# A change to a kernel

A Trainium2 kernel in Tile for eight cores. Each change is traced through the code before it is run; then its result is given, and at the end why.

## The inputs

From the reference program:

~~~python
kernel_name = 'mk_adaln_d1_jaxref_r4_a2eb44'
~~~

The reference program's inputs, by name, type and shape, before any split over the cores:

~~~text
L0_attn_x: bfloat16 [8, 1024, 256]
L0_attn_wq: bfloat16 [256, 256]
L0_attn_aq: bfloat16 [16, 256]
L0_attn_bq: bfloat16 [256, 16]
L0_attn_wk: bfloat16 [256, 256]
L0_attn_ak: bfloat16 [16, 256]
L0_attn_bk: bfloat16 [256, 16]
L0_attn_wv: bfloat16 [256, 256]
L0_attn_av: bfloat16 [16, 256]
L0_attn_bv: bfloat16 [256, 16]
L0_attn_wo: bfloat16 [256, 256]
L0_attn_ao: bfloat16 [16, 256]
L0_attn_bo: bfloat16 [256, 16]
L0_ffn_Wg: bfloat16 [4, 256]
L0_ffn_bg: bfloat16 [4]
L0_ffn_Wi: bfloat16 [1024, 256]
L0_ffn_Wo: bfloat16 [256, 1024]
L0_ffn_A: bfloat16 [4, 4, 256]
L0_ffn_B: bfloat16 [4, 1024, 4]
L0_c: bfloat16 [8, 256]
L0_wmod: bfloat16 [256, 1536]
~~~

## The kernel

This version passes the check below. Lines that stand in the diff are not repeated here, as marked.

~~~python
import numpy as np
import concourse.bass as bass
from concourse import mybir
BF = mybir.dt.bfloat16
F32 = mybir.dt.float32
ALU = mybir.AluOpType
AF = mybir.ActivationFunctionType
# ... lines 8 to 13 stand in the diff
    b = ("core_a", "core_b", "hbm")
    return {"L0_attn_x": (b, None, None), "L0_c": (b, None)}
def kernel(tc, ins, outs):
    nc = tc.nc
    out = outs[0]
    x = ins["L0_attn_x"]
    ctxs = []
    def pool(*a, **k):
        p = tc.tile_pool(*a, **k)
        ctxs.append(p)
        return p.__enter__()
    cst = pool(name="cst", bufs=1)
    big = pool(name="big", bufs=1)
# ... lines 27 to 42 stand in the diff
    Aall = cst.tile([128, 256], BF, name="Aall")
# ... lines 44 to 56 stand in the diff
    nc.sync.dma_start(out=WoS[:], in_=ins["L0_ffn_Wo"].rearrange("(t p) f -> p t f", p=128))
    GA = cst.tile([20, 256], BF, name="GA")
    nc.sync.dma_start(out=GA[0:4, :], in_=ins["L0_ffn_Wg"][:, :])
    nc.sync.dma_start(out=GA[4:20, :], in_=ins["L0_ffn_A"].rearrange("e r d -> (e r) d"))
    Bf = cst.tile([128, 4, 8, 4], BF, name="Bf")
    nc.sync.dma_start(out=Bf[:], in_=ins["L0_ffn_B"].rearrange("e (p j) r -> p e j r", j=8))
# ... lines 63 to 84 stand in the diff
    nc.vector.scalar_tensor_tensor(sl[:], th[:], 1.0, c2[:], ALU.add, ALU.mult)
    sl2 = cst.tile([2, 2, 128], BF, name="sl2")
    slf = cst.tile([2, 128], F32, name="slf")
    nc.vector.tensor_scalar(slf[:], sl[:], 0.5, None, ALU.mult)
    nc.vector.tensor_copy(sl2[:, 0, :], slf[:])
    nc.vector.tensor_tensor(sl2[:, 1, :], slf[:], sl2[:, 0, :], ALU.subtract)
    sT_ps = ps_m.tile([128, 4], BF, name="sT_ps", tag="m")
    for hl in range(2):
        nc.tensor.transpose(sT_ps[:, 2 * hl:2 * hl + 2], sl2[:, hl, :], ident[0:2, 0:2])
    sT = cst.tile([128, 2, 2], BF, name="sT")
    nc.vector.tensor_copy(sT[:], sT_ps[:].rearrange("p (a b) -> p a b", a=2))
# ... lines 96 to 102 stand in the diff
                    for hl in range(2):
# ... lines 104 to 120 stand in the diff
                nc.tensor.matmul(ps[:, dt, ot * 128:(ot + 1) * 128], lhsT=wraw[n][:, ot, dt * 128:(dt + 1) * 128],
                                 rhs=ident[:], start=(dt + ot == 0), stop=False)
            nc.tensor.matmul(ps[:, dt, :], lhsT=Aall[32 * i:32 * i + 16, dt * 128:(dt + 1) * 128],
# ... lines 124 to 236 stand in the diff
                    nc.tensor.matmul(gp[:, i, :], lhsT=srep[:, hl, k, :], rhs=wmod[:, k, j * 256:(j + 1) * 256],
# ... lines 238 to 261 stand in the diff
                for t in range(2):
# ... lines 263 to 290 stand in the diff
        L = wk_.tile(sh, F32, name="L")
        nc.vector.tensor_tensor(L[:], R[:, :, 0:4], bgb[:].unsqueeze(1).to_broadcast(sh), ALU.add)
        prb = prio[:].unsqueeze(1).to_broadcast(sh)
        def top(Lx, nm):
            m = wk_.tile([128, 2], F32, name="m" + nm)
            nc.vector.tensor_reduce(m[:], Lx[:], AX.X, ALU.max)
            e = wk_.tile(sh, F32, name="e" + nm)
            nc.vector.tensor_tensor(e[:], Lx[:], bc(m[:]), ALU.is_equal)
            nc.vector.tensor_tensor(e[:], e[:], prb, ALU.mult)
            pm = wk_.tile([128, 2], F32, name="pm" + nm)
            nc.vector.tensor_reduce(pm[:], e[:], AX.X, ALU.max)
            k = wk_.tile(sh, F32, name="k" + nm)
# ... lines 303 to 387 stand in the diff
                                  in_=every[c][:, :, t * 256:(t + 1) * 256])
    for p in reversed(ctxs):
        p.__exit__(None, None, None)
~~~

## The check

Each version is built for the chip and then run in the instruction-level simulator with its race detector on. The run must end, and the outputs must be finite and agree with the reference within bounds. A version can fail by a data race, a semaphore race, a deadlock, NaN or inf, wrong values, a read of memory that it has not written, or a refusal by the build. The simulator fills memory that was never written with NaN and refuses most reads of bytes that still belong to an earlier tile. Tile gives a tile its slot at its first write; tiles of one tag take their slots in the order in which the code first writes them, while other ready work may be reordered; a deadlock over slots is found when the kernel is built.

## Change 1, to the kernel above

~~~diff
--- before.py
+++ after.py
@@ -8,6 +8,7 @@
 AX = mybir.AxisListType
 PSUM = bass.MemoryType.PSUM
 NCH = 4
+ORDER = (1, 0, 2, 3)
 CW = 256
 SHIFT = 40.0
 def input_shard_spec():
@@ -27,16 +28,15 @@
     wk_ = pool(name="work", bufs=2)
     pp = pool(name="pp", bufs=6)
     ps_s = pool(name="ps_s", bufs=2, space=PSUM)
-    ps_c = pool(name="ps_c", bufs=1, space=PSUM)
-    ps_m = pool(name="ps_m", bufs=3, space=PSUM)
+    ps_c = pool(name="ps_c", bufs=2, space=PSUM)
+    ps_f = pool(name="ps_f", bufs=1, space=PSUM)
+    ps_m = pool(name="ps_m", bufs=2, space=PSUM)
     xs = big.tile([128, 8, 256], BF, name="xs")
-    for a, b in ((0, 2), (2, 4), (4, 8)):
+    def ldx(a, b):
         nc.sync.dma_start(out=xs[:, a:b, :], in_=x[:, a * 128:b * 128].rearrange("o (t p) d -> p (o t) d", p=128))
     c2 = cst.tile([2, 128], BF, name="c2")
-    nc.scalar.dma_start(out=c2[:], in_=ins["L0_c"].rearrange("o (k p) -> (o k) p", k=2))
     wmod = big.tile([128, 2, 1536], BF, name="wmod")
     wsrc = ins["L0_wmod"].rearrange("(k p) n -> p k n", p=128)
-    nc.scalar.dma_start(out=wmod[:, :, 0:512], in_=wsrc[:, :, 0:512])
     wraw = {}
     for n in "qkvo":
         wraw[n] = big.tile([128, 2, 256], BF, name="w" + n)
@@ -44,13 +44,33 @@
     Ball = cst.tile([128, 2, 4, 32], BF, name="Ball")
     nc.vector.memset(Ball[:], 0.0)
     nc.vector.memset(Aall[:], 0.0)
-    def ldw(n, i):
+    def lda(n, eng):
+        i = "qkvo".index(n)
+        eng.dma_start(out=Aall[32 * i:32 * i + 16, :], in_=ins["L0_attn_a" + n][:, :])
+    def ldb(n, eng):
+        i = "qkvo".index(n)
+        eng.dma_start(out=Ball[:, :, i, 0:16], in_=ins["L0_attn_b" + n].rearrange("(t p) r -> p t r", p=128))
+    def ldw(n):
         nc.sync.dma_start(out=wraw[n][:], in_=ins["L0_attn_w" + n].rearrange("(t p) d -> p t d", p=128))
-        nc.scalar.dma_start(out=Aall[32 * i:32 * i + 16, :], in_=ins["L0_attn_a" + n][:, :])
-        nc.scalar.dma_start(out=Ball[:, :, i, 0:16], in_=ins["L0_attn_b" + n].rearrange("(t p) r -> p t r", p=128))
-    for i, n in enumerate("qkvo"):
-        ldw(n, i)
-    nc.scalar.dma_start(out=wmod[:, :, 512:1536], in_=wsrc[:, :, 512:1536])
+    warm = cst.tile([1, 8], F32, name="warm")
+    nc.vector.memset(warm[:], 0.0)
+    nc.scalar.dma_start(out=c2[:], in_=ins["L0_c"].rearrange("o (k p) -> (o k) p", k=2))
+    ldx(2, 4)
+    nc.scalar.activation(warm[:], warm[:], AF.Exp)
+    for n in "qkvo":
+        ldb(n, nc.gpsimd)
+    nc.sync.dma_start(out=wmod[:, :, 0:512], in_=wsrc[:, :, 0:512])
+    ldw("q")
+    ldw("k")
+    lda("q", nc.sync)
+    lda("k", nc.sync)
+    ldx(0, 2)
+    ldw("v")
+    lda("v", nc.sync)
+    ldx(4, 8)
+    lda("o", nc.sync)
+    ldw("o")
+    nc.sync.dma_start(out=wmod[:, :, 512:1536], in_=wsrc[:, :, 512:1536])
     WiS = big.tile([128, 8, 256], BF, name="WiS")
     nc.sync.dma_start(out=WiS[:], in_=ins["L0_ffn_Wi"].rearrange("(p j) d -> p j d", j=8))
     WoS = big.tile([128, 2, 1024], BF, name="WoS")
@@ -63,22 +83,23 @@
     bgb = cst.tile([128, 4], BF, name="bgb")
     nc.sync.dma_start(out=bgb[:], in_=ins["L0_ffn_bg"][:].partition_broadcast(128))
     ident = cst.tile([128, 128], BF, name="ident")
-    nc.gpsimd.memset(ident[:], 0.0)
-    nc.gpsimd.affine_select(out=ident[:], in_=ident[:], compare_op=ALU.not_equal, fill=1.0, base=0,
+    nc.vector.memset(ident[:], 1.0)
+    nc.gpsimd.affine_select(out=ident[:], in_=ident[:], compare_op=ALU.is_equal, fill=0.0, base=0,
                             pattern=[[-1, 128]], channel_multiplier=1)
     mk = np.zeros((128, 2), np.float32)
     mk[:, 0] = ((np.arange(128) // 16) % 2 == 0)
     mk[:, 1] = 1 - mk[:, 0]
     mkd = nc.inline_tensor(mk, name="pairmask")
     pmask = cst.tile([128, 2], F32, name="pmask")
-    nc.sync.dma_start(out=pmask[:], in_=mkd[:, :])
+    nc.scalar.dma_start(out=pmask[:], in_=mkd[:, :])
     prio = cst.tile([128, 4], F32, name="prio")
     for e in range(4):
         nc.vector.memset(prio[:, e:e + 1], float(4 - e))
     mhalf = cst.tile([128, 8], F32, name="mhalf")
     nc.vector.memset(mhalf[:], -0.5)
     V = big.tile([128, 8, 16, 32], BF, name="V")
-    nc.gpsimd.memset(V[:, :, :, 16:32], 1.0)
+    lo_t = [big.tile([128, 2, 64], BF, name=f"lo{i}") for i in range(NCH)]
+    Bp2 = cst.tile([128, 8, 64], BF, name="Bp2")
     th = cst.tile([2, 128], F32, name="th")
     nc.scalar.activation(th[:], c2[:], AF.Tanh, scale=0.5)
     sl = cst.tile([2, 128], F32, name="sl")
@@ -96,7 +117,6 @@
     modc = cst.tile([128, 8], F32, name="modc")
     def mod_cols(first, col0):
         ps = ps_m.tile([128, 4], F32, name="modps", tag="m")
-        n = 0
         for jj in range(2):
             for dt in range(2):
                 for k in range(2):
@@ -104,17 +124,44 @@
                         nc.tensor.matmul(ps[:, 2 * jj + dt:2 * jj + dt + 1],
                                          lhsT=wmod[:, k, (first + jj) * 256 + dt * 128:(first + jj) * 256 + dt * 128 + 128],
                                          rhs=sT[:, hl, k:k + 1], start=(k + hl == 0), stop=(k + hl == 2))
-                        n += 1
         nc.vector.tensor_copy(modc[:, col0:col0 + 2], ps[:, 0:2])
         nc.vector.tensor_scalar(modc[:, col0 + 2:col0 + 4], ps[:, 2:4], 1.0, None, ALU.add)
-    mod_cols(0, 0)
-    bt_ps = ps_m.tile([128, 256], BF, name="bt_ps", tag="m")
-    for ot in range(2):
-        nc.tensor.transpose(bt_ps[:, ot * 128:(ot + 1) * 128], Ball[:, ot].rearrange("p a b -> p (a b)"), ident[:])
+    hT = big.tile([128, 2, 1024], BF, name="hT")
+    h2T = big.tile([128, 2, 1024], BF, name="h2T")
+    def ln_stats(src):
+        mv = wk_.tile([128, 2, 2], F32, name="mv", bufs=4)
+        for t in range(2):
+            st = wk_.tile([128, 6], F32, name="st", bufs=4)
+            nc.vector.bn_stats(st[:], src(t))
+            nc.vector.bn_aggr(mv[:, t, :], st[:])
+        ve = wk_.tile([128, 2], F32, name="ve", bufs=4)
+        nc.gpsimd.tensor_scalar(ve[:], mv[:, :, 1], 1.0, 1e-5, ALU.mult, ALU.add)
+        rs = wk_.tile([128, 2], F32, name="rs", bufs=4)
+        nc.gpsimd.tensor_tensor(rs[:], ve[:], mhalf[:, 0:2], ALU.pow)
+        return mv, rs
+    def ln_norm(src, mv, rs, eng):
+        xn = wk_.tile([128, 2, 256], BF, name="xn", bufs=4)
+        for t in range(2):
+            eng.tensor_scalar(xn[:, t, :], src(t), mv[:, t, 0:1], rs[:, t:t + 1], ALU.subtract, ALU.mult)
+        return xn
+    def ln_tr(xn, c, dst, mcol, act=False):
+        ps = ps_m.tile([128, 2, 256], BF, name="lnps", tag="m")
+        for dt in range(2):
+            for t in range(2):
+                nc.tensor.transpose(ps[:, dt, t * 128:(t + 1) * 128], xn[:, t, dt * 128:(dt + 1) * 128], ident[:])
+        for dt in range(2):
+            sc, bi = modc[:, mcol + 2 + dt:mcol + 3 + dt], modc[:, mcol + dt:mcol + dt + 1]
+            o = dst[:, dt, c * CW:(c + 1) * CW]
+            if act and dt == 1:
+                nc.scalar.activation(o, ps[:, dt, :], AF.Identity, scale=sc, bias=bi)
+            else:
+                nc.vector.tensor_scalar(o, ps[:, dt, :], sc, bi, ALU.mult, ALU.add)
+    lx = lambda c: (lambda t: xs[:, 2 * c + t, :])
+    l2 = lambda c: (lambda t: x2[:, 2 * c + t, :])
     Bt = cst.tile([128, 256], BF, name="Bt")
-    nc.scalar.mul(Bt[:], bt_ps[:], 1.0 / 16.0)
     WT = {}
-    def mkw(n, i):
+    def mkw(n):
+        i = "qkvo".index(n)
         ps = ps_m.tile([128, 2, 256], F32, name="wps", tag="m")
         for dt in range(2):
             for ot in range(2):
@@ -124,113 +171,103 @@
                              rhs=Bt[32 * i:32 * i + 16, :], start=False, stop=(dt == 1))
         WT[n] = big.tile([128, 2, 256], BF, name="WT" + n)
         return ps
-    for i, n in enumerate("qkv"):
-        ps = mkw(n, i)
-        if n == "k":
-            nc.vector.tensor_copy(WT[n][:], ps[:])
-        else:
-            nc.scalar.copy(WT[n][:], ps[:])
-    hT = big.tile([128, 2, 1024], BF, name="hT")
-    h2T = big.tile([128, 2, 1024], BF, name="h2T")
-    def ln_T(src, c, dst, mcol):
-        mv = wk_.tile([128, 2, 2], F32, name="mv")
-        for t in range(2):
-            st = wk_.tile([128, 6], F32, name="st")
-            nc.vector.bn_stats(st[:], src(t))
-            nc.vector.bn_aggr(mv[:, t, :], st[:])
-        ve = wk_.tile([128, 2], F32, name="ve")
-        nc.gpsimd.tensor_scalar(ve[:], mv[:, :, 1], 1.0, 1e-5, ALU.mult, ALU.add)
-        rs = wk_.tile([128, 2], F32, name="rs")
-        nc.gpsimd.tensor_tensor(rs[:], ve[:], mhalf[:, 0:2], ALU.pow)
-        nb = wk_.tile([128, 2], F32, name="nb")
-        nc.vector.scalar_tensor_tensor(nb[:], mv[:, :, 0], -1.0, rs[:], ALU.mult, ALU.mult)
-        xn = wk_.tile([128, 2, 256], BF, name="xn")
-        for t in range(2):
-            nc.gpsimd.tensor_scalar(xn[:, t, :], src(t), rs[:, t:t + 1], nb[:, t:t + 1], ALU.mult, ALU.add)
-        ps = ps_m.tile([128, 2, 256], BF, name="lnps", tag="m")
-        for dt in range(2):
-            for t in range(2):
-                nc.tensor.transpose(ps[:, dt, t * 128:(t + 1) * 128], xn[:, t, dt * 128:(dt + 1) * 128], ident[:])
-        for dt in range(2):
-            nc.vector.tensor_scalar(dst[:, dt, c * CW:(c + 1) * CW], ps[:, dt, :], modc[:, mcol + 2 + dt:mcol + 3 + dt],
-                                    modc[:, mcol + dt:mcol + dt + 1], ALU.mult, ALU.add)
     qT = big.tile([128, 2, 1024], BF, name="qT")
     kX = [big.tile([128, 2, 1024], BF, name=f"kX{i}") for i in range(2)]
-    def proj(c):
-        sl_ = slice(c * CW, (c + 1) * CW)
-        qp = ps_m.tile([128, 2, 256], F32, name="qp", tag="m")
+    def proj_mm(n, c):
+        p = ps_m.tile([128, 2, 256], F32, name=n + "p", tag="m")
         for mt in range(2):
             for k in range(2):
-                nc.tensor.matmul(qp[:, mt, :], lhsT=WT["q"][:, k, mt * 128:(mt + 1) * 128], rhs=hT[:, k, sl_],
-                                 start=(k == 0), stop=(k == 1))
-        nc.vector.tensor_copy(qT[:, :, sl_], qp[:])
-        kp = ps_m.tile([128, 2, 256], F32, name="kp", tag="m")
-        for mt in range(2):
-            for k in range(2):
-                nc.tensor.matmul(kp[:, mt, :], lhsT=WT["k"][:, k, mt * 128:(mt + 1) * 128], rhs=hT[:, k, sl_],
-                                 start=(k == 0), stop=(k == 1))
-        for par in range(2):
-            nc.vector.tensor_scalar(kX[par][:, :, sl_], kp[:], pmask[:, par:par + 1], None, ALU.mult)
-        vp = ps_m.tile([128, 2, 256], F32, name="vp", tag="m")
-        for t in range(2):
-            for k in range(2):
-                nc.tensor.matmul(vp[:, t, :], lhsT=hT[:, k, c * CW + t * 128:c * CW + (t + 1) * 128], rhs=WT["v"][:, k, :],
-                                 start=(k == 0), stop=(k == 1))
-        nc.vector.tensor_copy(V[:, 2 * c:2 * c + 2, :, 0:16], vp[:].rearrange("p t (h d) -> p t h d", d=16))
-    def attn(c):
-        cu = wk_.tile([128, 4, 256], BF, name="cu")
+                if n == "v":
+                    nc.tensor.matmul(p[:, mt, :], lhsT=hT[:, k, c * CW + mt * 128:c * CW + (mt + 1) * 128],
+                                     rhs=WT["v"][:, k, :], start=(k == 0), stop=(k == 1))
+                else:
+                    nc.tensor.matmul(p[:, mt, :], lhsT=WT[n][:, k, mt * 128:(mt + 1) * 128],
+                                     rhs=hT[:, k, c * CW:(c + 1) * CW], start=(k == 0), stop=(k == 1))
+        return p
+    def proj(n, c, act=False):
+        sl_ = slice(c * CW, (c + 1) * CW)
+        p = proj_mm(n, c)
+        if n == "q":
+            if act:
+                nc.scalar.copy(qT[:, :, sl_], p[:])
+            else:
+                nc.vector.tensor_copy(qT[:, :, sl_], p[:])
+        elif n == "k":
+            for par in range(2):
+                if act and par == 0:
+                    nc.scalar.activation(kX[par][:, :, sl_], p[:], AF.Copy, scale=pmask[:, par:par + 1])
+                else:
+                    nc.vector.tensor_scalar(kX[par][:, :, sl_], p[:], pmask[:, par:par + 1], None, ALU.mult)
+        else:
+            nc.vector.tensor_copy(V[:, 2 * c:2 * c + 2, :, 0:16], p[:].rearrange("p t (h d) -> p t h d", d=16))
+    def g_proj(c):
+        mv, rs = ln_stats(lx(c))
+        yield
+        xn = ln_norm(lx(c), mv, rs, nc.gpsimd)
+        yield
+        yield
+        ln_tr(xn, c, hT, 0)
+        yield
+        proj("q", c)
+        yield
+        proj("k", c)
+        yield
+        proj("v", c)
+        yield
+    cus = {}
+    units = []
+    for c in ORDER:
         for g in range(4):
-            mt, j0 = g // 2, 2 * (g % 2)
-            cx = ps_c.tile([128, 256], F32, name="cx")
             order = [2 * c, 2 * c + 1] + list(range(2 * c))
             for n, kb in enumerate(order):
-                off = 128 if kb == 2 * c + 1 else 0
-                w = 256 - off
-                S = ps_s.tile([128, 2, 2, 256], F32, name="S")
-                for par in range(2):
-                    for jj in range(2):
-                        r = 32 * (j0 + jj)
-                        nc.tensor.matmul(S[:, jj, par, 0:w], lhsT=kX[par][r:r + 32, mt, kb * 128:(kb + 1) * 128],
-                                         rhs=qT[r:r + 32, mt, c * CW + off:(c + 1) * CW], start=True, stop=True)
-                P = pp.tile([128, 4, 256], BF, name="P")
-                nc.scalar.activation(P[:, :, 0:w], S[:, :, :, 0:w].rearrange("p a b q -> p (a b) q"), AF.Exp,
-                                     scale=0.25, bias=-SHIFT)
-                if kb >= 2 * c:
-                    nc.gpsimd.affine_select(out=P[:, :, 0:128], in_=P[:, :, 0:128], pattern=[[0, 4], [1, 128]],
-                                            compare_op=ALU.is_ge, fill=0.0, base=0, channel_multiplier=-1)
-                for i in range(4):
-                    nc.tensor.matmul(cx[32 * i:32 * i + 32, off:256], lhsT=V[:, kb, 4 * g + i, :], rhs=P[:, i, 0:w],
-                                     start=(n == 0), stop=(n == len(order) - 1), skip_group_check=True)
-            nc.vector.tensor_copy(cu[:, g, :], cx[:])
-        return cu
+                units.append((c, g, kb, n == 0, n == len(order) - 1))
+    Sx, Px, Cx = {}, {}, {}
+    def u_scores(u):
+        c, g, kb, first, last = units[u]
+        mt, j0 = g // 2, 2 * (g % 2)
+        off = 128 if kb == 2 * c + 1 else 0
+        w = 256 - off
+        S = Sx[u] = ps_s.tile([128, 2, 2, 256], F32, name="S", tag="S")
+        for par in range(2):
+            for jj in range(2):
+                r = 32 * (j0 + jj)
+                nc.tensor.matmul(S[:, jj, par, 0:w], lhsT=kX[par][r:r + 32, mt, kb * 128:(kb + 1) * 128],
+                                 rhs=qT[r:r + 32, mt, c * CW + off:(c + 1) * CW], start=True, stop=True)
+    def u_exp(u):
+        c, g, kb, first, last = units[u]
+        w = 128 if kb == 2 * c + 1 else 256
+        S = Sx.pop(u)
+        P = Px[u] = pp.tile([128, 4, 256], BF, name="P")
+        nc.scalar.activation(P[:, :, 0:w], S[:, :, :, 0:w].rearrange("p a b q -> p (a b) q"), AF.Exp,
+                             scale=0.25, bias=-SHIFT)
+        if kb >= 2 * c:
+            nc.gpsimd.affine_select(out=P[:, :, 0:128], in_=P[:, :, 0:128], pattern=[[0, 4], [1, 128]],
+                                    compare_op=ALU.is_ge, fill=0.0, base=0, channel_multiplier=-1)
+    def u_pv(u):
+        c, g, kb, first, last = units[u]
+        off = 128 if kb == 2 * c + 1 else 0
+        P = Px.pop(u)
+        if first:
+            Cx[0] = ps_c.tile([128, 256], F32, name="cx")
+            if g == 0:
+                cus[c] = wk_.tile([128, 4, 256], BF, name="cu")
+        cx = Cx[0]
+        for i in range(4):
+            nc.tensor.matmul(cx[32 * i:32 * i + 32, off:256], lhsT=V[:, kb, 4 * g + i, :], rhs=P[:, i, 0:256 - off],
+                             start=first, stop=last, skip_group_check=True)
+        if last:
+            nc.vector.tensor_copy(cus[c][:, g, :], cx[:])
+            if g == 3:
+                gens.append(g_finish(c))
     x2 = big.tile([128, 8, 256], F32, name="x2")
-    def post(c, cu):
-        cT = wk_.tile([128, 2, 256], BF, name="cT")
-        for t in range(2):
-            ps = ps_m.tile([128, 4, 4, 32], BF, name="cps", tag="m")
-            for g in range(4):
-                nc.tensor.transpose(ps[:, g].rearrange("p a b -> p (a b)"), cu[:, g, t * 128:(t + 1) * 128], ident[:])
-            rc = wk_.tile([128, 4, 4], F32, name="rc")
-            nc.vector.reciprocal(rc[:], ps[:, :, :, 16])
-            cn = wk_.tile([128, 16, 16], BF, name="cn")
-            nc.vector.tensor_tensor(cn[:], ps[:].rearrange("p a b e -> p (a b) e")[:, :, 0:16],
-                                    rc[:].rearrange("p a b -> p (a b)").unsqueeze(2).to_broadcast([128, 16, 16]), ALU.mult)
-            ps2 = ps_m.tile([128, 2, 128], BF, name="cps2", tag="m")
-            for k in range(2):
-                nc.tensor.transpose(ps2[:, k, :], cn[:].rearrange("p h d -> p (h d)")[:, k * 128:(k + 1) * 128], ident[:])
-            nc.vector.tensor_copy(cT[:, :, t * 128:(t + 1) * 128], ps2[:])
-        op = ps_m.tile([128, 2, 256], F32, name="op", tag="m")
-        for t in range(2):
-            for k in range(2):
-                nc.tensor.matmul(op[:, t, :], lhsT=cT[:, k, t * 128:(t + 1) * 128], rhs=WT["o"][:, k, :],
-                                 start=(k == 0), stop=(k == 1))
-        nc.vector.tensor_tensor(x2[:, 2 * c:2 * c + 2, :], op[:], xs[:, 2 * c:2 * c + 2, :], ALU.add)
     gsb = cst.tile([128, 2, 256], F32, name="gsb")
-    def prep_out():
+    def g_prep_out():
         mod_cols(3, 4)
+        srep = cst.tile([128, 2, 2, 128], BF, name="srep")
+        nc.gpsimd.tensor_copy(srep[:], sT[:].unsqueeze(3).to_broadcast([128, 2, 2, 128]))
+        yield
+        yield
         gp = ps_m.tile([128, 2, 256], F32, name="gp", tag="m")
-        srep = cst.tile([128, 2, 2, 128], BF, name="srep")
-        nc.vector.tensor_copy(srep[:], sT[:].unsqueeze(3).to_broadcast([128, 2, 2, 128]))
         for i, j in enumerate((2, 5)):
             for k in range(2):
                 for hl in range(2):
@@ -238,24 +275,36 @@
                                      start=(k + hl == 0), stop=(k + hl == 2))
         graw = cst.tile([128, 512], F32, name="graw")
         nc.vector.tensor_copy(graw[:], gp[:].rearrange("p a b -> p (a b)"))
+        yield
         gm = cst.tile([128, 512], F32, name="gm")
+        sg = cst.tile([128, 512], F32, name="sg")
+        nc.gpsimd.tensor_scalar(sg[:], graw[:], 0.0, 2.0, ALU.is_ge, ALU.mult)
         nc.vector.scalar_tensor_tensor(gm[:], graw[:], -1.0, graw[:], ALU.mult, ALU.max)
-        sg = cst.tile([128, 512], F32, name="sg")
-        nc.vector.tensor_scalar(sg[:], graw[:], 0.0, 2.0, ALU.is_ge, ALU.mult)
-        nc.vector.tensor_scalar(sg[:], sg[:], -1.0, None, ALU.add)
-        nc.vector.scalar_tensor_tensor(gsb[:].rearrange("p a b -> p (a b)"), gm[:], 0.25, sg[:], ALU.max, ALU.mult)
-        ps = mkw("o", 3)
+        nc.vector.tensor_scalar(gm[:], gm[:], 0.25, None, ALU.max)
+        yield
+        nc.vector.scalar_tensor_tensor(gsb[:].rearrange("p a b -> p (a b)"), sg[:], -1.0, gm[:], ALU.add, ALU.mult)
+        ps = mkw("o")
         nc.vector.tensor_tensor(WT["o"][:], ps[:], gsb[:, 0:1, :].to_broadcast([128, 2, 256]), ALU.mult)
+        yield
     WiT = big.tile([128, 2, 8, 128], BF, name="WiT")
     WoT = big.tile([128, 8, 256], BF, name="WoT")
     GAT = cst.tile([128, 2, 20], BF, name="GAT")
     BT = big.tile([128, 8, 128], BF, name="BT")
-    def prep_ffn():
+    def g_prep_ffn():
         for k in range(2):
             ps = ps_m.tile([128, 8, 128], BF, name="wips", tag="m")
             for j in range(8):
                 nc.tensor.transpose(ps[:, j, :], WiS[:, j, k * 128:(k + 1) * 128], ident[:])
             nc.vector.tensor_copy(WiT[:, k], ps[:])
+            yield
+        ps = ps_m.tile([128, 2, 20], BF, name="gaps", tag="m")
+        for k in range(2):
+            nc.tensor.transpose(ps[:, k, :], GA[:, k * 128:(k + 1) * 128], ident[0:20, 0:20])
+        nc.vector.tensor_copy(GAT[:], ps[:])
+        Bs = Bf[:].rearrange("p e j r -> p j e r")
+        for o0 in (0, 32):
+            nc.gpsimd.tensor_copy(Bp2[:, :, o0:o0 + 16].rearrange("p j (e r) -> p j e r", r=4), Bs)
+        yield
         for jh in range(2):
             ps = ps_m.tile([128, 4, 256], BF, name="wops", tag="m")
             for j in range(4):
@@ -263,28 +312,58 @@
                     src = WoS[:, t, :].rearrange("p (q j) -> p j q", j=8)[:, jh * 4 + j, :]
                     nc.tensor.transpose(ps[:, j, t * 128:(t + 1) * 128], src, ident[:])
             nc.vector.tensor_tensor(WoT[:, jh * 4:(jh + 1) * 4, :], ps[:], gsb[:, 1:2, :].to_broadcast([128, 4, 256]), ALU.mult)
-        ps = ps_m.tile([128, 2, 20], BF, name="gaps", tag="m")
-        for k in range(2):
-            nc.tensor.transpose(ps[:, k, :], GA[:, k * 128:(k + 1) * 128], ident[0:20, 0:20])
-        nc.vector.tensor_copy(GAT[:], ps[:])
-        Bp = cst.tile([128, 8, 4, 4], BF, name="Bp")
-        nc.vector.tensor_copy(Bp[:], Bf[:].rearrange("p e j r -> p j e r"))
-        Bp2 = cst.tile([128, 8, 64], BF, name="Bp2")
-        nc.vector.memset(Bp2[:], 0.0)
-        nc.vector.tensor_copy(Bp2[:, :, 0:16], Bp[:].rearrange("p j e r -> p j (e r)"))
-        nc.vector.tensor_copy(Bp2[:, :, 32:48], Bp[:].rearrange("p j e r -> p j (e r)"))
+            yield
         ps = ps_m.tile([64, 8, 128], BF, name="btps", tag="m")
         for j in range(8):
             nc.tensor.transpose(ps[:, j, :], Bp2[:, j, :], ident[:])
         nc.vector.tensor_copy(BT[0:64], ps[:])
-    def ffn(c, ob):
-        ln_T(lambda t: x2[:, 2 * c + t, :], c, h2T, 4)
+        yield
+    every = [big.tile([128, 8, 512], BF, name=f"ev{c}") for c in range(NCH)]
+    obs = [big.tile([128, 2, 256], BF, name=f"ob{c}") for c in range(NCH)]
+    flock = []
+    def g_finish(c, tail=False):
+        tail = c == ORDER[-1]
+        cu = cus[c]
+        cT = wk_.tile([128, 2, 256], BF, name="cT")
+        cns = []
+        for t in range(2):
+            ps = ps_m.tile([128, 4, 4, 32], BF, name="cps", tag="m")
+            for g in range(4):
+                nc.tensor.transpose(ps[:, g].rearrange("p a b -> p (a b)"), cu[:, g, t * 128:(t + 1) * 128], ident[:])
+            rc = wk_.tile([128, 4, 4], F32, name="rc")
+            nc.vector.reciprocal(rc[:], ps[:, :, :, 16])
+            cn = wk_.tile([128, 16, 16], BF, name="cn", bufs=4)
+            nc.vector.tensor_tensor(cn[:], ps[:].rearrange("p a b e -> p (a b) e")[:, :, 0:16],
+                                    rc[:].rearrange("p a b -> p (a b)").unsqueeze(2).to_broadcast([128, 16, 16]), ALU.mult)
+            cns.append(cn)
+            yield
+        ps2 = ps_m.tile([128, 2, 2, 128], BF, name="cps2", tag="m")
+        for t in range(2):
+            for k in range(2):
+                nc.tensor.transpose(ps2[:, k, t, :], cns[t][:].rearrange("p h d -> p (h d)")[:, k * 128:(k + 1) * 128], ident[:])
+        nc.vector.tensor_copy(cT[:], ps2[:].rearrange("p k t q -> p k (t q)"))
+        yield
+        op = ps_m.tile([128, 2, 256], F32, name="op", tag="m")
+        for t in range(2):
+            for k in range(2):
+                nc.tensor.matmul(op[:, t, :], lhsT=cT[:, k, t * 128:(t + 1) * 128], rhs=WT["o"][:, k, :],
+                                 start=(k == 0), stop=(k == 1))
+        nc.vector.tensor_tensor(x2[:, 2 * c:2 * c + 2, :], op[:], xs[:, 2 * c:2 * c + 2, :], ALU.add)
+        yield
+        mv, rs = ln_stats(l2(c))
+        yield
+        xn = ln_norm(l2(c), mv, rs, nc.vector if tail else nc.gpsimd)
+        yield
+        if not tail:
+            yield
+        ln_tr(xn, c, h2T, 4, act=tail)
+        yield
         rp = ps_m.tile([128, 2, 20], F32, name="rp", tag="m")
         for t in range(2):
             for k in range(2):
                 nc.tensor.matmul(rp[:, t, :], lhsT=h2T[:, k, c * CW + t * 128:c * CW + (t + 1) * 128], rhs=GAT[:, k, :],
                                  start=(k == 0), stop=(k == 1))
-        R = wk_.tile([128, 2, 20], F32, name="R")
+        R = wk_.tile([128, 2, 20], F32, name="R", bufs=3)
         nc.vector.tensor_copy(R[:], rp[:])
         sh = [128, 2, 4]
         bc = lambda ap: ap.unsqueeze(2).to_broadcast(sh)
@@ -303,85 +382,155 @@
             nc.vector.tensor_tensor(k[:], e[:], bc(pm[:]), ALU.is_equal)
             return m, k
         m1, k1 = top(L, "1")
+        yield
+        lo = lo_t[c]
+        low = R[:, :, 4:20].rearrange("p t (e r) -> p t e r", r=4)
         L2 = wk_.tile(sh, F32, name="L2")
         nc.vector.scalar_tensor_tensor(L2[:], k1[:], -1e30, L[:], ALU.mult, ALU.add)
         m2, k2 = top(L2, "2")
+        kd = wk_.tile(sh, F32, name="kd")
+        nc.vector.tensor_tensor(kd[:], k2[:], k1[:], ALU.subtract)
+        le = nc.vector if tail else nc.gpsimd
+        for t in range(2):
+            for kk, o0 in ((k1, 0), (kd, 32)):
+                le.tensor_tensor(lo[:, t, o0:o0 + 16].rearrange("p (e r) -> p e r", r=4), low[:, t],
+                                 kk[:, t].unsqueeze(2).to_broadcast([128, 4, 4]), ALU.mult)
         d = wk_.tile([128, 2, 5], F32, name="d")
         nc.vector.tensor_tensor(d[:, :, 0:4], L[:], bc(m1[:]), ALU.subtract)
         nc.vector.tensor_tensor(d[:, :, 4], m2[:], m1[:], ALU.subtract)
+        yield
+        yield
+        lps = ps_m.tile([64, 2, 128], BF, name="lps", tag="m")
+        for t in range(2):
+            nc.tensor.transpose(lps[:, t, :], lo[:, t, :], ident[:])
+        lT = wk_.tile([64, 256], BF, name="lT")
+        nc.vector.tensor_copy(lT[:], lps[:].rearrange("p t q -> p (t q)"))
         ex = wk_.tile([128, 2, 5], F32, name="ex")
         nc.scalar.activation(ex[:], d[:], AF.Exp)
         z = wk_.tile([128, 2], F32, name="z")
         nc.vector.tensor_reduce(z[:], ex[:, :, 0:4], AX.X, ALU.add)
-        w = wk_.tile([128, 2, 2], F32, name="w")
+        w = wk_.tile([128, 2, 2], F32, name="w", bufs=3)
         nc.vector.reciprocal(w[:, :, 0], z[:])
         nc.vector.tensor_tensor(w[:, :, 1], w[:, :, 0], ex[:, :, 4], ALU.mult)
-        lo = wk_.tile([128, 2, 64], BF, name="lo")
-        nc.gpsimd.memset(lo[:], 0.0)
-        low = R[:, :, 4:20].rearrange("p t (e r) -> p t e r", r=4)
-        kd = wk_.tile(sh, F32, name="kd")
-        nc.vector.tensor_tensor(kd[:], k2[:], k1[:], ALU.subtract)
-        for t in range(2):
-            for kk, o0 in ((k1, 0), (kd, 32)):
-                nc.gpsimd.tensor_tensor(lo[:, t, o0:o0 + 16].rearrange("p (e r) -> p e r", r=4), low[:, t],
-                                        kk[:, t].unsqueeze(2).to_broadcast([128, 4, 4]), ALU.mult)
-        lps = ps_m.tile([64, 2, 128], BF, name="lps", tag="m")
-        for t in range(2):
-            nc.tensor.transpose(lps[:, t, :], lo[:, t, :], ident[:])
-        lT = wk_.tile([64, 256], BF, name="lT")
-        nc.vector.tensor_copy(lT[:], lps[:].rearrange("p t q -> p (t q)"))
         rr = [wk_.tile([128, 8, 256], BF, name=f"rr{s}") for s in range(2)]
+        yield
         hs = slice(c * CW, (c + 1) * CW)
-        for fp in range(4):
-            ps = ps_m.tile([128, 2, 256], F32, name="fps", tag="m")
-            for f in range(2):
-                j = 2 * fp + f
-                for k in range(2):
-                    nc.tensor.matmul(ps[:, f, :], lhsT=WiT[:, k, j, :], rhs=h2T[:, k, hs], start=(f + k == 0), stop=False)
-                nc.tensor.matmul(ps[:, f, :], lhsT=BT[0:16, j, :], rhs=lT[0:16, :], start=False, stop=(f == 1))
-            nc.vector.tensor_scalar(rr[0][:, 2 * fp:2 * fp + 2, :], ps[:], 0.0, None, ALU.max)
-            for f in range(2):
-                j = 2 * fp + f
-                nc.tensor.matmul(ps[:, f, :], lhsT=BT[32:48, j, :], rhs=lT[32:48, :], start=False, stop=(f == 1),
-                                 skip_group_check=True)
-            nc.vector.tensor_scalar(rr[1][:, 2 * fp:2 * fp + 2, :], ps[:], 0.0, None, ALU.max)
-        for t in range(2):
-            po = ps_m.tile([128, 2, 256], F32, name="po", tag="m")
+        def f_base(ps, j, f):
+            for k in range(2):
+                nc.tensor.matmul(ps[:, f, :], lhsT=WiT[:, k, j, :], rhs=h2T[:, k, hs], start=(f + k == 0), stop=False)
+        def f_lora(ps, j, f, s):
+            nc.tensor.matmul(ps[:, f, :], lhsT=BT[32 * s:32 * s + 16, j, :], rhs=lT[32 * s:32 * s + 16, :], start=False,
+                             stop=(f == 1), skip_group_check=True)
+        if not tail:
+            while flock:
+                yield
+            flock.append(c)
+            for fp in range(4):
+                ps = ps_f.tile([128, 2, 256], F32, name="fps", tag="f")
+                for f in range(2):
+                    f_base(ps, 2 * fp + f, f)
+                for s in range(2):
+                    for f in range(2):
+                        f_lora(ps, 2 * fp + f, f, s)
+                    nc.vector.tensor_scalar(rr[s][:, 2 * fp:2 * fp + 2, :], ps[:], 0.0, None, ALU.max)
+                    yield
+        else:
+            Ss = []
+            for hf in range(2):
+                S = ps_s.tile([128, 2, 2, 256], F32, name="Sf", tag="S")
+                Ss.append(S)
+                for b in range(2):
+                    for f in range(2):
+                        f_base(S[:, b], 4 * hf + 2 * b + f, f)
+            for s in range(2):
+                for hf in range(2):
+                    for b in range(2):
+                        for f in range(2):
+                            f_lora(Ss[hf][:, b], 4 * hf + 2 * b + f, f, s)
+                        o = rr[s][:, 4 * hf + 2 * b:4 * hf + 2 * b + 2, :]
+                        if b == 0:
+                            nc.vector.tensor_scalar(o, Ss[hf][:, b], 0.0, None, ALU.max)
+                        else:
+                            nc.scalar.activation(o, Ss[hf][:, b], AF.Relu)
+        for t in range(2):
+            po = ps_f.tile([128, 2, 256], F32, name="po", tag="f")
             for s in range(2):
                 for j in range(8):
                     nc.tensor.matmul(po[:, s, :], lhsT=rr[s][:, j, t * 128:(t + 1) * 128], rhs=WoT[:, j, :],
                                      start=(j == 0), stop=(j == 7))
+                if s == 0:
+                    yield
             tm = wk_.tile([128, 256], F32, name="tm")
             nc.vector.scalar_tensor_tensor(tm[:], po[:, 0, :], w[:, t, 0:1], x2[:, 2 * c + t, :], ALU.mult, ALU.add)
-            nc.vector.scalar_tensor_tensor(ob[:, t, :], po[:, 1, :], w[:, t, 1:2], tm[:], ALU.mult, ALU.add)
-    every = [big.tile([128, 8, 512], BF, name=f"ev{c}") for c in range(NCH)]
-    obs = [big.tile([128, 2, 256], BF, name=f"ob{c}") for c in range(NCH)]
-    lx = lambda c: (lambda t: xs[:, 2 * c + t, :])
+            nc.vector.scalar_tensor_tensor(obs[c][:, t, :], po[:, 1, :], w[:, t, 1:2], tm[:], ALU.mult, ALU.add)
+            yield
+        if not tail:
+            flock.pop()
+        cc.remote_dma_broadcast_einops(every[c][:], obs[c][:].rearrange("p t d -> p (t d)"), remote_sem=cc.sems[c],
+                                       repeat="R p f -> S p R f")
+    E = mybir.EngineType
     with tc.collective(replica_groups=[list(range(8))], shared_outs=[e[:] for e in every], sems=NCH) as cc:
-        ln_T(lx(0), 0, hT, 0)
-        proj(0)
-        cus = {}
-        cus[0] = attn(0)
-        ln_T(lx(1), 1, hT, 0)
-        proj(1)
-        cus[1] = attn(1)
-        for c in (2, 3):
-            ln_T(lx(c), c, hT, 0)
-            proj(c)
-        prep_out()
-        prep_ffn()
-        def finish(c):
-            post(c, cus[c])
-            ffn(c, obs[c])
-            cc.remote_dma_broadcast_einops(every[c][:], obs[c][:].rearrange("p t d -> p (t d)"), remote_sem=cc.sems[c],
-                                           repeat="R p f -> S p R f")
-        cus[2] = attn(2)
-        finish(0)
-        finish(1)
-        cus[3] = attn(3)
-        finish(2)
-        finish(3)
-        for c in range(NCH):
+        with tc.manual_schedule(engines={E.PE, E.Activation, E.DVE, E.Pool}):
+            gens = []
+            c0, c1 = ORDER[0], ORDER[1]
+            st0 = ln_stats(lx(c0))
+            xn0 = ln_norm(lx(c0), *st0, nc.vector)
+            bt_ps = ps_m.tile([128, 256], BF, name="bt_ps", tag="m")
+            for ot in range(2):
+                nc.tensor.transpose(bt_ps[:, ot * 128:(ot + 1) * 128], Ball[:, ot].rearrange("p a b -> p (a b)"), ident[:])
+            nc.scalar.mul(Bt[:], bt_ps[:], 1.0 / 16.0)
+            for n in "qk":
+                ps = mkw(n)
+                nc.scalar.copy(WT[n][:], ps[:])
+            mod_cols(0, 0)
+            ln_tr(xn0, c0, hT, 0, act=True)
+            proj("q", c0, act=True)
+            proj("k", c0, act=True)
+            st1 = ln_stats(lx(c1))
+            xn1 = ln_norm(lx(c1), *st1, nc.vector)
+            nc.gpsimd.memset(V[:, 0:4, :, 16:32], 1.0)
+            u_scores(0)
+            ps = mkw("v")
+            nc.vector.tensor_copy(WT["v"][:], ps[:])
+            u_scores(1)
+            u_exp(0)
+            proj("v", c0)
+            ln_tr(xn1, c1, hT, 0)
+            proj("q", c1)
+            proj("k", c1)
+            u_exp(1)
+            u_scores(2)
+            proj("v", c1)
+            nc.gpsimd.memset(V[:, 4:8, :, 16:32], 1.0)
+            nc.gpsimd.memset(Bp2[:], 0.0)
+            for c in range(NCH):
+                nc.gpsimd.memset(lo_t[c][:], 0.0)
+            def g_chain(*gs):
+                for g in gs:
+                    yield from g
+            def step():
+                for g in list(gens):
+                    try:
+                        next(g)
+                    except StopIteration:
+                        gens.remove(g)
+            need = g_chain(g_proj(ORDER[2]), g_prep_out(), g_proj(ORDER[3]), g_prep_ffn())
+            gens.append(need)
+            LAG = 2
+            for u in range(2, len(units) + LAG):
+                if u + 1 < len(units):
+                    if units[u + 1][0] == ORDER[2] and need in gens:
+                        for _ in need:
+                            pass
+                        gens.remove(need)
+                    u_scores(u + 1)
+                if u < len(units):
+                    u_exp(u)
+                u_pv(u - LAG)
+                step()
+            while gens:
+                step()
+        for c in ORDER:
             cc.wait_inc(cc.sems[c], 16, acquire=[every[c][:]])
             for t in range(2):
                 nc.sync.dma_start(out=out[:, c * CW + t * 128:c * CW + (t + 1) * 128, :].rearrange("r p d -> p r d"),
~~~

### Trace

1. The diff in order.
   - Hunk 1 adds `ORDER`.
   - Hunk 2 changes the PSUM pools: `ps_c` bufs 1 to 2, a new `ps_f` bufs 1, `ps_m` bufs 3 to 2. Loads become `ldx`.
   - Hunk 3 reorders loads (`lda`, `ldb`, `ldw`) and adds `warm`.
   - Hunk 4 rebuilds `ident`, moves `pmask` to the scalar queue, and adds `lo_t` and `Bp2`.
   - Hunks 5 and 6 split layer norm and projection.
   - Hunk 6 also replaces `attn` by `u_scores`, `u_exp`, `u_pv` on tags `S`, `P`, `cx`.
   - Hunks 7 and 8 turn the preparation into generators.
   - Hunks 8 and 9 make `g_finish`, with tags `m`, `f` and, in the tail, `S`.
   - Hunk 9 adds `tc.manual_schedule` and the step loop.

2. PSUM space, since three pool lines changed. The Trainium skill's PSUM page gives 8 banks of 2 KiB per partition.
   - `S` is `[128, 2, 2, 256]` F32: 1024 values, 4096 bytes, 2 banks. Two slots take 4 banks. `Sf` carries the same tag and shape, so it adds nothing.
   - `cx` is `[128, 256]` F32: 1024 bytes. Tile pads a PSUM tile to one bank, so two slots take 2 banks.
   - `fps` and `po` are `[128, 2, 256]` F32: 2048 bytes under tag `f`, one slot, 1 bank.
   - Tag `m` has F32 `[128, 2, 256]` and BF `[128, 8, 128]` as largest: 2048 bytes, 1 bank. Two slots take 2 banks.
   - Sum: 4 + 2 + 1 + 2 = 9 banks against 8.
   - The old code: 4 + 1 + 3 = 8 banks, which agrees with its passing.

3. Could the ninth bank be avoided? Raw bytes are 8192 + 2048 + 2048 + 4096 = 16384, exactly 16 KiB. The total fits only if two `cx` tiles shared one bank. The stated padding of PSUM to one bank, and the rule that two live tiles never share a bank, exclude that. Could lifetimes be disjoint instead? All four pools are entered through `pool(...)` and closed only by the final `for p in reversed(ctxs)`, so all are open together. Nothing printed frees one early. The request exceeds the memory by one bank.

4. Loads and constants. Is `ident` right? It is set to 1.0, then `affine_select` with `is_equal` keeps `p - j == 0` and fills 0.0 elsewhere: an identity. `warm` has its memset before its activation. `Aall` and `Ball` are zeroed before their DMAs, and the four names in `lda` and `ldb` are all loaded, as are all four `ldw`. `xs` is covered by 2:4, 0:2 and 4:8. `wmod` is covered by two column ranges.

5. Does a matmul read something not yet produced? With `ORDER = (1, 0, 2, 3)` the units per chunk are 16, 8, 24 and 32, 80 in all. Unit 0 uses `kb=2` of chunk 1, whose `q` and `k` are projected first. Unit 2 uses `kb=0`, and `proj("k", c1)` stands before `u_scores(2)`. `u_pv(0)` comes at `u = 2`, after both `proj("v", ...)` and the memset of `V[:, 0:4, :, 16:32]`.

6. Is `WT["o"]` there for the first `g_finish`? `need` steps once per unit from `u = 2`. `g_proj` has 7 yields and `g_prep_out` 5, so `WT["o"]` is made at step 12, `u = 13`. Chunk 1 ends with unit 15, at `u = 17`, and its `op` comes three steps later. At `u = 23` the next unit belongs to chunk 2, so `need` is drained. `GAT`, `WiT` and `BT` exist before the router of chunk 1 at about `u = 25`.

7. Does a slot wait close a cycle? `u_scores(u + 1)` precedes `u_exp(u)`, but `u_exp(u - 1)` was issued earlier, so two `S` slots suffice at `u = 2`, in the middle and at `u = 78`. Every `m` tile is evacuated before the generator yields. The single `f` slot is held across yields, and `flock` keeps a second non-tail generator out. The tail starts at `u = 81`, by when chunk 2, begun at 49, has had its roughly 25 steps. Two `cu` slots suffice: chunk 1's `cu` is read at `u = 17` and 18, before chunk 2's first copy near `u = 31`. `ex`, `z` and the `k` tiles are used within short stretches.

8. Is the accumulation kept? In the tail each `S[:, b]` is one 2 KiB bank. `f_base` starts only at `f + k == 0`, and the second column half finds its bits clear and overwrites, as the PSUM page of the Trainium skill says. The `lo` term for `s = 1` is added after the reads for `s = 0`, which Tile orders on the same tile. DVE reads bank `b = 0` and ScalarE bank `b = 1`.

9. Operands. `kX` by `AF.Copy` takes a `[128, 1]` scale from SBUF. The GpSimd operations read `xs`, `x2`, `mv`, `graw` and `Bf`, among others, all in SBUF, never PSUM. The sign becomes `2*(g >= 0)` less 1 and multiplies the clamped magnitude, as before. `lo_t` and `Bp2` get a whole memset before partial writes: `lo_t` before any `g_finish`, `Bp2` before `need` reaches its copies.

10. Weighing. The dataflow, order and slots trace through with no cycle and no unwritten read. What remains is the PSUM total of 9 padded banks against 8, which no schedule changes and which is met while the kernel is built. The doubt is whether two 1 KiB `cx` slots could be packed into one bank, since the raw bytes fit exactly. The padding rule speaks against it. The forecast is a refusal by the build for lack of PSUM space.

Verdict before the run: the build refuses it (chance of passing: 22 in 100).

### Result

The version was refused by the build.

~~~text
ValueError: Not enough space for pool "ps_m" with 4 kb per partition, max_allocated=0 in MemoryType.PSUM. There was 1 banks left
Pool allocated at kernel.py:32
~~~

## Trying a fix

Step 2 found it: after `ps_s`, `ps_c` and `ps_f` take 4 + 2 + 1 banks, "1 banks left" meets the 4 kb of `ps_m`. One slot for `cx` supplies the missing bank; each `cx` is copied to `cus` before the next is written, and `ps_m` keeps two slots.

~~~diff
--- before.py
+++ after.py
@@ -29,5 +29,5 @@
     pp = pool(name="pp", bufs=6)
     ps_s = pool(name="ps_s", bufs=2, space=PSUM)
-    ps_c = pool(name="ps_c", bufs=2, space=PSUM)
+    ps_c = pool(name="ps_c", bufs=1, space=PSUM)
     ps_f = pool(name="ps_f", bufs=1, space=PSUM)
     ps_m = pool(name="ps_m", bufs=2, space=PSUM)
~~~

The pools now ask for 4 + 1 + 1 + 2 = 8 banks, exactly what there is. The risk is a cycle over the single `cx` slot under `tc.manual_schedule`, but `u_pv` issues the copy out of a finished `cx` before the next group's first matmul, on PE and DVE alike. A fault in the many other rewritten lines may still have been hidden behind the refusal, which is the larger doubt. Chance of passing: 82 in 100.

The patched version stopped with an error in the simulator.

~~~text
concourse.bass_interp.WorkerFailure: Worker process crashed during simulation: 1 (exit code 1), 2 (exit code 1), 3 (exit code 1), 4 (exit code 1), 5 (exit code 1), 6 (exit code 1), 7 (exit code 1), 8 (exit code 1)
Worker 1 raised RuntimeError: Attempt to read from psum tensor fps_1039 but that data is in the middle of an accumulation group.
(The other workers' errors are in this exception's `raised`, and on stderr.)
~~~

### A second try, on top of the first

The space fault is gone: the kernel was built and ran until a read of `fps`, so the first patch held and a fault that the refusal hid now shows. The message finds `fps` "in the middle of an accumulation group". `f_base` opens that group with `start=(f + k == 0)` and no `skip_group_check`. Its stop at `f == 1` now comes from `f_lora`, which change 1 gave `skip_group_check=True` for both values of `s`; so the tracker likely never sees the group close before `tensor_scalar` reads `ps`. The old kernel made the `s = 0` lora matmul checked, and only the later additions with `BT[32:48]` skipped. The repair lets the `s = 0` stop be counted and leaves the skip to `s = 1`, which adds after the close. The tail calls the same `f_lora`, so one line mends both; `u_pv` skips start and stop alike.

~~~diff
--- before.py
+++ after.py
@@ -421,5 +421,5 @@
         def f_lora(ps, j, f, s):
             nc.tensor.matmul(ps[:, f, :], lhsT=BT[32 * s:32 * s + 16, j, :], rhs=lT[32 * s:32 * s + 16, :], start=False,
-                             stop=(f == 1), skip_group_check=True)
+                             stop=(f == 1), skip_group_check=(s == 1))
         if not tail:
             while flock:
~~~

The checked stop at `s = 0`, `f = 1` closes the bank's group before the read, as in the old kernel, and flags and sums stay unchanged. New is that both `f_base` calls precede the lora matmuls, but all stay in one bank. The tail reads `S[:, 0]` while the group in `S[:, 1]` may still be open, which passes if the check goes by bank rather than tensor. That, and faults not yet reached, are the doubt. Chance of passing: 80 in 100.

The patched version passed the check.

The runs confirm both edits together; neither a chip nor a separate run of the second edit tested them. The first edit cures the refusal: it frees the bank and gives up the second `cx` slot that the change added; `bufs=1` in `ps_m` would free one too, untested. The second issues the same matmuls with the same flags and restores the checked stop before the read. So it repairs only what the simulator's group check sees, and mends no fault that a chip would meet. The pass does not prove that the group check goes by bank.

## Why change 1 failed

The rule that decides the refusal is that every PSUM slot is charged whole banks, out of the 8 per partition that the PSUM page of the Trainium skill gives. Before the change, one `cx` slot and three of tag `m` kept the total at 4 + 1 + 3 = 8.

The second fault has its own rule, which is the simulator's: an accumulation group opened by a checked matmul needs a checked stop before it is read. The hardware itself allows a synchronised read in the middle of a group. The earlier kernel's first LoRA matmuls had that stop.

On a chip. The build refuses this version, so no program exists and nothing reaches a chip.

The trace in hindsight. The forecast was right. Step 2 decided it, and step 3 ruled out an escape by early release or by packing. The doubt kept in step 10, whether two `cx` slots could share a bank, is settled by the message.

Step 1 misnumbers the hunks from the fifth on, since the diff has ten. Hunk 5 only drops `n = 0`. The split layer norm functions are added in hunk 6, and the split projection and the replacement of `attn` stand in hunk 7. The preparation generators span hunks 7 to 9, `g_finish` spans hunks 9 and 10, and `tc.manual_schedule` with the step loop is in hunk 10. The forecast does not rest on these numbers.

Steps 4 to 9 were not run on this version, because the build stopped first. Step 8 judged the sums and the start flags but passed over `skip_group_check`, which the simulator then stopped on. The patched version passed with the order of work unchanged and one `cx` slot, which supports what those steps found on data and slots.

To carry over. When a change adds a PSUM pool or alters `bufs`, add up the banks of all open pools with each slot rounded up to a whole 2 KiB bank; raw bytes that fit exactly can still exceed 8 banks. When matmuls are moved into a shared helper, also compare their `skip_group_check` with the old calls, so that in the simulator a checked start keeps a checked stop before the read; a group may also skip both alike, as in `u_pv`.
